# A change to a kernel

A Trainium2 kernel in raw Bass. Each change is traced through the code before it is run; then its result is given, and at the end why.

## The inputs

From the reference program:

~~~python
kernel_name = 'mk_sandwich_d4_jaxref_r8_ea86f2'
~~~

The reference program's inputs, by name, type and shape:

~~~text
L0_attn_x: float32 [8, 512, 128]
L0_attn_wq_w: float32 [128, 128]
L0_attn_wq_b: float32 [128]
L0_attn_wk_w: float32 [128, 128]
L0_attn_wk_b: float32 [128]
L0_attn_wv_w: float32 [128, 128]
L0_attn_wv_b: float32 [128]
L0_attn_wo_w: float32 [128, 128]
L0_attn_wo_b: float32 [128]
L0_attn_qn_w: float32 [8]
L0_attn_kn_w: float32 [8]
L0_ffn_w1_w: float32 [512, 128]
L0_ffn_w1_s: float32 [512]
L0_ffn_w2_w: float32 [512, 128]
L0_ffn_w2_s: float32 [512]
L0_ffn_h1_w: float32 [512, 512]
L0_ffn_h1_s: float32 [512]
L0_ffn_h2_w: float32 [512, 512]
L0_ffn_h2_s: float32 [512]
L0_ffn_w3_w: float32 [128, 512]
L0_ffn_w3_s: float32 [128]
L1_attn_W_qkv: float32 [384, 128]
L1_attn_b_qkv: float32 [384]
L1_ffn_norm_scale: float32 [128]
L1_ffn_gate_w: float32 [32, 128]
L1_ffn_gate_b: float32 [32]
L1_ffn_w1: float32 [32, 256, 128]
L1_ffn_b1: float32 [32, 256]
L1_ffn_w2: float32 [32, 128, 128]
L1_ffn_b2: float32 [32, 128]
L2_attn_norm_in_w: float32 [128]
L2_attn_conv_w: float32 [128, 1, 4]
L2_attn_conv_b: float32 [128]
L2_attn_q_w: float32 [128, 1024]
L2_attn_k_w: float32 [128, 1024]
L2_attn_v_w: float32 [128, 1024]
L2_attn_out_w: float32 [1024, 128]
L2_attn_alpha_w: float32 [128, 1024]
L2_attn_alpha_b: float32 [1024]
L2_attn_beta_w: float32 [128, 16]
L2_attn_beta_b: float32 [16]
L2_attn_head_norm_w: float32 [16, 64]
L2_attn_u1_w: float32 [128, 64]
L2_attn_u1_b: float32 [64]
L2_attn_u2_w: float32 [64, 128]
L2_attn_u2_b: float32 [128]
L2_attn_ff_norm_w: float32 [128]
L2_attn_ff_w1: float32 [128, 512]
L2_attn_ff_w3: float32 [128, 512]
L2_attn_ff_w2: float32 [512, 128]
L2_ffn_ln_w: float32 [128]
L2_ffn_Wg: float32 [128, 8]
L2_ffn_bg: float32 [8]
L2_ffn_W1a: float32 [8, 128, 512]
L2_ffn_b1a: float32 [8, 512]
L2_ffn_W1b: float32 [8, 128, 512]
L2_ffn_b1b: float32 [8, 512]
L2_ffn_W2: float32 [8, 512, 128]
L2_ffn_b2: float32 [8, 128]
L3_attn_Wq: float32 [128, 128]
L3_attn_bq: float32 [128]
L3_attn_Wdown: float32 [128, 32]
L3_attn_bdown: float32 [32]
L3_attn_Wup: float32 [32, 256]
L3_attn_bup: float32 [256]
L3_attn_Wout: float32 [128, 128]
L3_attn_bout: float32 [128]
L3_ffn_Wg: float32 [128, 8]
L3_ffn_gamma: float32 [8, 128]
L3_ffn_beta: float32 [8, 128]
L3_ffn_W1: float32 [8, 128, 512]
L3_ffn_b1: float32 [8, 512]
L3_ffn_W2: float32 [8, 512, 128]
L3_ffn_b2: float32 [8, 128]
~~~

## The kernel

This version passes the check below. Parts that the changes do not touch are left out, as marked.

~~~python
from contextlib import ExitStack
import numpy as np
import concourse.bass as bass
from concourse import mybir
F32 = mybir.dt.float32
I32 = mybir.dt.int32
ALU = mybir.AluOpType
ACT = mybir.ActivationFunctionType
AX = mybir.AxisListType
STAGES = (0, 1, 2, 3, 4, 5, 6, 7)
B, L, D = 8, 512, 128
P = 128
# ... lines 13 to 26 left out
class Core:
    def __init__(self, nc, ctx, A):
        self.nc, self.A = nc, A
        sb = lambda n, s: ctx.enter_context(nc.sbuf_tensor(n, s, F32))
        self.x = sb("x", [P, NT + TB, D])
        self.xn = sb("xn", [P, NT, D])
        self.xT = sb("xT", [P, (B + 1) * L])
        self.ident = sb("ident", [P, P])
        self.beta = sb("beta", [P, B, NT, 2])
        self.mhalf = sb("mhalf", [P, 64])
        self.sems = {}
# ... lines 38 to 43 stand in the diff
    def lasting_sem(self, name):
        if name not in self.sems:
            self.sems[name] = self.ctx.enter_context(self.nc.semaphore(name))
        return self.sems[name]
# ... lines 48 to 51 left out
class Stage:
# ... lines 53 to 56 left out
        core.stage_ctx, core.stage_tag, core.tokens = self.ctx, tag, {}
    def sb(self, name, shape, dt=F32):
        return self.ctx.enter_context(self.c.nc.sbuf_tensor(f"{self.tag}_{name}", shape, dt))
    def load(self, name, shape, group=0):
        t = self.sb(name, shape)
        self.loads.append((t, self.c.A[f"{self.tag}_{name}"], group))
        self.due[group] = self.c.load_counts[group] = self.c.load_counts.get(group, 0) + 16
        return t
    def issue_loads(self, sp):
        for t, src, group in self.loads:
            sp.dma_start(t[:], src).then_inc(self.c.lasting_sem(f"loaded{group}"), 16)
    def wait_loads(self, eng, group=0):
        eng.wait_ge(self.c.lasting_sem(f"loaded{group}"), self.due[group])
# ... lines 70 to 72 left out
    def __init__(self, st, name, eps, rms=False):
        self.st, self.eps, self.rms = st, eps, rms
# ... lines 75 to 108 left out
class Pre:
    def __init__(self, st, inner=None, eps=0.0, gamma=None, both=False, static=False):
        self.st, self.inner, self.gamma, self.both = st, inner, gamma, both
# ... lines 112 to 179 left out
    def pe(self, pe, b):
# ... lines 181 to 184 left out
        for n, src in enumerate(srcs):
# ... lines 186 to 190 left out
            if n == len(srcs) - 1:
                pe.drain().then_inc(self.y_free, 1)
    def act(self, a, b):
# ... lines 194 to 202 left out
        if self.both:
            a.drain().then_inc(self.t_free, 1)
            a.wait_ge(self.t_ready, 1)
            a.sem_clear(self.t_ready)
        a.activation(c.xT[:, bass.ds(b * L, L)], c.ps[7][:], ACT.Identity, scale=scale).then_inc(self.xT_ready, 1)
        a.drain().then_inc(self.t_free, 1)
class Post:
    def __init__(self, st):
        self.st = st
# ... lines 212 to 224 left out
def stage_ffn0(core):
    st = Stage(core, "f0")
# ... lines 227 to 243 left out
    with nc.Block() as block:
        @block.sync
        def _(sp):
            st.issue_loads(sp)
            sp.wait_ge(core.lasting_sem("zeros_ready"), 1)
            for xs, n in zip(core.xs, ROWS):
                for r in range(0, n, P * NT):
                    m = min(P * NT, n - r)
                    sp.dma_start(xs[r:r + m, :].rearrange("(p t) d -> p t d", p=P),
                                 core.xn[:, 0:m // P, :]).then_inc(core.lasting_sem("zeroed"), 16)
        @block.gpsimd
        def _(g):
            ch = Chain(g, core.lasting_sem("pool_chain"))
# ... lines 257 to 265 left out
        def _(pe):
# ... lines 267 to 281 left out
            with pe.Fori(0, B) as b:
                for m in range(1, HC):
                    up(m, c.xT[:, bass.ds(b * L, L)])
                for n, w in enumerate((h1, h2)):
# ... lines 286 to 295 left out
                    pe.drain().then_inc(h_free[n], 1)
# ... lines 297 to 310 left out
                pe.drain().then_inc(h_free[2], 1)
# ... lines 312 to 321 left out
        def _(a):
# ... lines 323 to 326 left out
            def silu(m):
# ... lines 328 to 333 left out
                a.drain().then_inc(free[i], 1)
            pre.act(a, 0)
            silu(0)
            with a.Fori(0, B) as b:
                for m in range(1, HC):
                    silu(m)
                for n, sc in enumerate((g1, g2)):
                    a.wait_ge(h_free[n + 1], 1)
                    a.sem_clear(h_free[n + 1])
                    for m in range(HC):
# ... lines 344 to 347 left out
                        a.drain().then_inc(free[m], 1)
# ... lines 349 to 359 left out
        def _(v):
            ch = Chain(v, core.lasting_sem("dve_chain"))
# ... lines 362 to 368 left out
            def gated(m):
# ... lines 370 to 376 left out
                d = v.drain()
# ... lines 378 to 421 left out
        self.sb = [-(-((n * L * topk + E * (blk - 1)) // blk) // self.BPS) for n in batches]
# ... lines 423 to 460 left out
def stage_routed(core, tag, inner, eps, residual, kind):
    st = Stage(core, tag)
    c, nc = core, core.nc
    s = lambda name: core.lasting_sem(f"{tag}_{name}")
    pl = PLANS[tag]
    E, K, FC, BLK, BPS, SB, G, RING, WR = pl.E, pl.topk, pl.FC, pl.blk, pl.BPS, pl.SB, pl.G, pl.ring, pl.wring
# ... lines 467 to 498 left out
        nb, c1 = st.sb("bias", [P, WR, BPS, 2]), st.sb("c1", [P, 1])
# ... lines 500 to 512 left out
    T_, Y_, R_, C_ = 4, 5, 6, 7
    xs = [c.xs[g][0:pl.sb[g] * L, :] for g in range(G)]
    os = [nc.dram_tensor(f"{tag}_rows_out{g}", (pl.sb[g] * L, D), F32, kind="Internal").ap() for g in range(G)]
# ... lines 516 to 541 left out
    with nc.Block() as block:
        @block.sync
        def _(sp):
            st.issue_loads(sp)
            def weights(k):
                g = pl.group(k)
                q = (k - pl.k0[g]) * BPS
                sp.wait_ge(map_ready, g + 1)
                if k >= WR:
                    sp.wait_ge(d_ps, (k - WR + 1) * FC)
                e = nc.values_load_multi_w_load_instructions(bmap[g][0:1, q:q + BPS], engines=(mybir.EngineType.SP,),
                                                             min_val=0, max_val=E - 1)[1]
                for j in range(BPS):
                    sp.dma_start(w[:, k % WR * BPS + j, :],
                                 c.A[f"{tag}_w"][bass.ds(e[j], 1), :, :].rearrange("o p n -> p (o n)")).then_inc(w_in[k % WR], 16)
            def rows_in(k):
                g = pl.group(k)
                r = (k - pl.k0[g]) * L
                sp.wait_ge(scattered[g], 16 * tiles[g] * K)
                if k >= RING:
                    sp.wait_ge(x_ps, k - RING + 1)
                sp.dma_start(xg[:, k % RING], xs[g][r:r + L, :].rearrange("(p t) d -> p t d", p=P)).then_inc(x_in[k % RING], 16)
# ... lines 564 to 573 left out
        def _(g):
            ch = Chain(g, core.lasting_sem("pool_chain"))
# ... lines 576 to 582 left out
            def gather(i, j, tile):
                n = j * TB + tile
                for k in range(K):
                    g.indirect_dma_start(out=back[:, n, k, :], out_offset=None, in_=os[i],
                                         in_offset=bass.IndirectOffsetOnAxis(ap=idx[i][:, n, k:k + 1], axis=0)).then_inc(got[j], 16)
# ... lines 588 to 745 left out
        def _(a):
            def turned(b, early=False):
# ... lines 748 to 751 left out
                a.activation(xTs[:, b % 2, :], c.ps[bank], ACT.Identity, scale=1.0 if relu else gamma[:, 0:1]).then_inc(xT_ready, 1)
# ... lines 753 to 778 left out
            def front(u):
                k, m, i = u // FC, u % FC, u % DEPTH
                a.wait_ge(a_ps, u + 1)
                if relu:
                    if u >= DEPTH:
                        a.wait_ge(d_ps, u - DEPTH + 1)
                    for j in range(BPS):
                        r = a.activation(h[:, i, cols(j)], c.ps[u % 4][:, cols(j)], ACT.Relu,
                                         bias=w[:, k % WR * BPS + j, pl.BA + m:pl.BA + m + 1])
# ... lines 788 to 792 left out
                if silu:
                    for j in range(BPS):
                        r = a.activation(ta[:, i, cols(j)], c.ps[bank][:, cols(j)], ACT.Silu,
                                         bias=w[:, k % WR * BPS + j, pl.BA + m:pl.BA + m + 1])
# ... lines 797 to 804 left out
                a.drain()
                a.activation(tc[:, i, :], ta[:, i, :], ACT.Sigmoid, scale=-1.702, bias=c1[:]).then_inc(ta_ready, 1)
# ... lines 807 to 851 left out
        def _(v):
            ch = Chain(v, core.lasting_sem("dve_chain"))
# ... lines 854 to 998 left out
            v.wait_ge(core.lasting_sem("zeroed"), 16 * core.zeroing)
# ... lines 1000 to 1067 left out
H, HD = 16, 8
# ... lines 1069 to 1074 left out
def stage_attn0(core):
    st = Stage(core, "a0")
# ... lines 1077 to 1102 left out
    def half(h):
        return slice(h * (P // 2), (h + 1) * (P // 2))
    with nc.Block() as block:
# ... lines 1106 to 1109 left out
        def _(g):
            ch = Chain(g, core.lasting_sem("pool_chain"))
# ... lines 1112 to 1331 left out
        def _(v):
            ch = Chain(v, core.lasting_sem("dve_chain"))
# ... lines 1334 to 1433 left out
def stage_attn1(core):
    st = Stage(core, "a1")
# ... lines 1436 to 1441 left out
    xn, xT = st.sb("xn", [P, 2, TB, D]), st.sb("xT", [P, 2, L])
# ... lines 1443 to 1453 left out
    with nc.Block() as block:
# ... lines 1455 to 1458 left out
        def _(g):
            ch = Chain(g, core.lasting_sem("pool_chain"))
# ... lines 1461 to 1470 left out
        def _(pe):
# ... lines 1472 to 1478 left out
            def queries(b):
                pe.wait_ge(xT_ready, b + 1)
                pe.matmul(c.ps[3][:], wq[:], xT[:, b % 2, :], start=True, stop=True).then_inc(q_ps, 1)
            def keys(b):
                pe.matmul(c.ps[2][:], wk[:], xT[:, b % 2, :], start=True, stop=True).then_inc(k_ps, 1)
# ... lines 1484 to 1547 left out
        def _(a):
            def copy_input(b):
                a.wait_ge(xT_ps, b + 1)
                a.activation(xT[:, b % 2, :], c.ps[7][:], ACT.Copy).then_inc(xT_ready, 1)
            def queries(b):
                a.wait_ge(q_ps, b + 1)
                a.activation(q[:], c.ps[3][:], ACT.Identity, bias=bq[:]).then_inc(q_ready, 1)
            def keys(b):
                a.wait_ge(k_ps, b + 1)
                a.activation(k[:], c.ps[2][:], ACT.Identity, bias=bk[:]).then_inc(k_ready, 1)
# ... lines 1558 to 1582 left out
        def _(v):
            ch = Chain(v, core.lasting_sem("dve_chain"))
# ... lines 1585 to 1644 left out
def stage_attn3(core):
    st = Stage(core, "a3")
# ... lines 1647 to 1659 left out
    xn, xT = st.sb("xn", [P, TB, D]), st.sb("xT", [P, L])
# ... lines 1661 to 1688 left out
    with nc.Block() as block:
# ... lines 1690 to 1693 left out
        def _(g):
            ch = Chain(g, core.lasting_sem("pool_chain"))
# ... lines 1696 to 1739 left out
        def _(pe):
# ... lines 1741 to 1748 left out
            def project(b):
# ... lines 1750 to 1752 left out
                pe.matmul(c.ps[3][0:LAT, :], wd[:], xT[:], start=True, stop=True).then_inc(lat_ps, 1)
# ... lines 1754 to 1762 left out
            def score_sums(n):
# ... lines 1764 to 1771 left out
                pe.drain().then_inc(qk_read, 1)
            def value_sums(n):
# ... lines 1774 to 1782 left out
                pe.drain().then_inc(pv_read, 1)
                if t == TB - 1:
                    pe.drain().then_inc(o_ps, 1)
# ... lines 1786 to 1817 left out
        def _(a):
            st.wait_loads(a)
            def input_norm(b):
# ... lines 1821 to 1823 left out
                for t in range(TB):
                    r = a.activation(xn[:, t, :], c.x[:, b * TB + t, :], ACT.Identity, scale=rstd[:, b % 2, t:t + 1],
                                     bias=shift[:, b % 2, t:t + 1])
                r.then_inc(xn_ready, 1)
            def copy_input(b):
                a.wait_ge(x_ps, b + 1)
                a.activation(xT[:], c.ps[3][:], ACT.Copy).then_inc(xT_ready, 1)
            def copy_latent(b):
                a.wait_ge(lat_ps, b + 1)
                a.activation(lat[:], c.ps[3][0:LAT, :], ACT.Identity, bias=bd[:]).then_inc(lat_ready, 1)
# ... lines 1834 to 1870 left out
        def _(v):
            ch = Chain(v, core.lasting_sem("dve_chain"))
# ... lines 1873 to 1881 left out
            def rotate(b):
# ... lines 1883 to 1892 left out
                half = HD // 2
# ... lines 1894 to 1907 left out
            def centre(n):
# ... lines 1909 to 1913 left out
                v.drain().then_inc(s_read, 1)
# ... lines 1915 to 1975 left out
DH, NPAIR = 64, 8
CH = 64
NC = L // CH
LEVELS = 6
KCONV = 4
# ... lines 1981 to 2003 stand in the diff
        @block.sync
        def _(sp):
            st.issue_loads(sp)
        @block.gpsimd
        def _(g):
            ch = Chain(g, core.lasting_sem("pool_chain"))
# ... lines 2010 to 2017 left out
        def _(pe):
# ... lines 2019 to 2026 left out
            def betas(b):
# ... lines 2028 to 2033 left out
                for u in range(NC):
                    for h in range(2):
                        r = pe.matmul(c.psum[h * DH:(h + 1) * DH, 6 + i, u * NPAIR:(u + 1) * NPAIR],
# ... lines 2037 to 2050 stand in the diff
            a.wait_ge(hp_zero, 1)
            a.sem_clear(hp_zero)
            def conv_in(b):
                i = b % 2
                a.wait_ge(t_ready[i], 1)
                a.sem_clear(t_ready[i])
                a.activation(hp[:, i, pad:], c.ps[4 + i], ACT.Identity, scale=gamma[:]).then_inc(hp_ready[i], 1)
            def silu(b):
                i = b % 2
# ... lines 2060 to 2073 stand in the diff
            ch.reset()
            st.wait_loads(v)
            def first(b):
                n1.dve_stats(v, ch, rows_of(b))
# ... lines 2078 to 2094 left out
            def betas(b):
# ... lines 2096 to 2098 left out
                r = v.tensor_tensor(bt[:, b * NC:(b + 1) * NC, :], c.ps[6 + i][:, 0:NC * NPAIR].rearrange("p (u a) -> p u a", u=NC),
                                    bb[:].unsqueeze(1).broadcast_to((P, NC, NPAIR)), ALU.add)
# ... lines 2101 to 2118 left out
            v.drain().then_inc(b_ready, 1)
    st.ctx.close()
def stage_delta(core):
    st = Stage(core, "e")
    c, nc, s = core, core.nc, core.sem
    load = st.load
    HC = CH // 2
    low = load("low", [P, LEVELS, HC])
    lowi = st.sb("lowi", [P, LEVELS, HC], I32)
    eye = load("eye", [P, CH])
    eyei = st.sb("eyei", [P, CH], I32)
    ow = load("ow", [P, NPAIR, D])
    hnw = load("hnw", [P, NPAIR])
    ones, hm = st.sb("ones", [P, DH]), st.sb("headmask", [P, 2])
    half_power = st.sb("half_power", [P, 16])
    W, hs = st.sb("w", [P, WCOLS]), st.sb("hs", [P, L])
    sq, kn, kqn, kdn = st.sb("sq", [P, 2, L]), st.sb("kn", [P, L]), st.sb("kqn", [P, 2, L]), st.sb("kdn", [P, 2, L])
    al, be, tail, tailn = st.sb("al", [P, L]), st.sb("be", [P, L]), st.sb("tail", [P, L]), st.sb("tailn", [P, L])
    k, kd, kdH, tH = st.sb("k", [P, L]), st.sb("kd", [P, 2, L]), st.sb("kdH", [P, 2, L]), st.sb("tH", [P, TB])
    N = st.sb("N", [P, LEVELS - 1, L])
    T, TT0, TT, TTH = (st.sb(n, [P, L]) for n in ("T", "TT0", "TT", "TTH"))
    Z, ZX, TX, NA = st.sb("Z", [P, NC, HC]), st.sb("ZX", [P, TB, CH]), st.sb("TX", [P, TB, CH]), st.sb("NA", [P, TB, CH])
    AT, ATX = st.sb("AT", [P, L]), st.sb("ATX", [P, TB, 4, CH])
    ket, bvn, bv = st.sb("ket", [P, NC, DH]), st.sb("bvn", [P, NC, DH]), st.sb("bv", [P, NC, DH])
    owp = st.sb("owp", [P, D])
    S, U = st.sb("S", [P, DH]), st.sb("U", [P, 2, DH])
    y, ysq = st.sb("y", [P, L]), st.sb("ysq", [P, L])
    ssb, rk = st.sb("ssb", [P, 2, TB, 2]), st.sb("rk", [P, TB, 2])
    rq = [st.sb(f"rq{n}", [P, 2 * TB]) for n in range(3)]
    su, sums = st.sb("su", [P, TB, 2]), st.sb("sums", [P, 4 * TB])
# ... lines 2149 to 2155 stand in the diff
    d_ps, at_free, gr0_ps, gr_ps, gr_fwd, gr_free = s("diag_ps"), s("AT_free"), s("gram0_ps"), s("gram_ps"), s("gram_seen"), s("gram_free")
    n_ready, lv_ready = s("N_ready"), s("scaled_ready")
    z_ps, z_ready = [s(f"Z{h}_ps") for h in range(2)], [s(f"Z{h}_ready") for h in range(2)]
# ... lines 2159 to 2165 left out
    Z_, T_, G_, H_, O_, Q_, K_, X_ = range(8)
    LAST = B * NPAIR
    UNROLL = 13
    def half(h):
        return slice(h * DH, (h + 1) * DH)
    def chunk(u):
        return slice(u * CH, (u + 1) * CH)
# ... lines 2173 to 2178 left out
    def tails(l, of=tail):
        if l == 0:
            return al[:]
# ... lines 2182 to 2188 left out
    eyes = eye[:].unsqueeze(1).broadcast_to((P, NC, CH))
    with nc.Block() as block_:
        @block_.sync
# ... lines 2192 to 2201 stand in the diff
        def _(g):
            ch = Chain(g, core.lasting_sem("pool_chain"))
            ch.reset()
# ... lines 2205 to 2217 left out
            def hidden(i):
                g.tensor_copy(hs[:], c.xT[:, bass.ds((i % B) * L, L)]).then_inc(hs_ready, 1)
# ... lines 2220 to 2224 left out
            def gated_queries():
                g.wait_ge(al_ready, 1)
                g.sem_clear(al_ready)
                return g.tensor_tensor(kdn[:, 1, :], kqn[:, 1, :], al[:], ALU.mult)
            def gated_keys():
                g.wait_ge(kq_ready, 1)
                g.sem_clear(kq_ready)
                return g.tensor_tensor(kdn[:, 0, :], kqn[:, 0, :], al[:], ALU.mult)
# ... lines 2233 to 2256 left out
            with g.Fori(0, LAST + 1) as i:
# ... lines 2258 to 2270 left out
                g.tensor_copy(owp[:], ow[:, bass.ds(((i + LAST - 1) % LAST) // B, 1), :].rearrange("p o d -> p (o d)"))
# ... lines 2272 to 2295 left out
        def _(pe):
# ... lines 2297 to 2356 left out
            def cross_z():
                pe.wait_ge(t_ready, 1)
                pe.sem_clear(t_ready)
                for t in range(TB):
                    for h in range(2):
                        r = pe.matmul(c.psum[half(h), Z_, chunk(t)], NA[half(h), t, :], T[half(h), chunk(2 * t)], start=True, stop=True)
                r.then_inc(zx_ps, 1)
            def cross_t():
# ... lines 2365 to 2368 left out
                for t in range(TB):
                    for h in range(2):
                        r = pe.matmul(c.psum[half(h), Z_, chunk(TB + t)], ZX[half(h), t, :], TTH[half(h), chunk(2 * t + 1)],
                                      start=True, stop=True)
                r.then_inc(tx_ps, 1)
            def solve(t):
# ... lines 2375 to 2380 left out
                for h in range(2):
                    pe.matmul(c.psum[half(h), H_, P:P + DH], TTH[half(h), chunk(2 * t)], bv[half(h), 2 * t, :], start=True, stop=True)
                for h in range(2):
                    pe.matmul(c.psum[half(h), H_, P + DH:2 * P], TX[half(h), t, :], bv[half(h), 2 * t, :], start=True, stop=False)
                for h in range(2):
                    r = pe.matmul(c.psum[half(h), H_, P + DH:2 * P], TTH[half(h), chunk(2 * t + 1)], bv[half(h), 2 * t + 1, :],
                                  start=False, stop=True)
                r.then_inc(u_ps, 1)
            def state_and_output(t):
                pe.wait_ge(u_ready, 1)
                pe.sem_clear(u_ready)
                if t + 1 < TB:
                    for n in range(2):
                        for h in range(2):
                            r = pe.matmul(c.psum[half(h), H_, 2 * P:2 * P + DH], ket[half(h), 2 * t + n, :], U[half(h), n, :],
                                          start=(n == 0), stop=(n == 1))
                    r.then_inc(s_ps, 1)
                for h in range(2):
                    pe.matmul(c.psum[half(h), O_, block(t)], U[half(h), 0, :], ATX[half(h), t, 0:2, :],
                              start=(t == 0), stop=False, skip_group_check=True)
                for h in range(2):
                    r = pe.matmul(c.psum[half(h), O_, chunk(2 * t + 1)], U[half(h), 1, :], ATX[half(h), t, 2, :],
# ... lines 2403 to 2405 left out
            def from_state(t):
# ... lines 2407 to 2411 left out
                for n in range(2):
                    for h in range(2):
                        r = pe.matmul(c.psum[half(h), H_, chunk(n)], kdH[half(h), 0, chunk(2 * t + n)], S[half(h), :],
                                      start=True, stop=True)
                r.then_inc(p_ps, 1)
                for h in range(2):
                    pe.matmul(c.psum[half(h), O_, block(t)], S[half(h), :], kdH[half(h), 1, block(t)],
                              start=True, stop=False, skip_group_check=True)
            def project_q():
# ... lines 2421 to 2424 left out
                pe.matmul(c.ps[Q_][:], W[:, 0:P], hs[:], start=True, stop=True)
            def project_k():
                pe.matmul(c.ps[K_][:], W[:, P:2 * P], hs[:], start=True, stop=True).then_inc(qk_ps, 1)
            def sums_by_head(of, at, t, done):
                for bank, other in ((X_, 0), (K_, 1)):
                    for h in range(2):
                        a = 1 - h if other else h
                        r = pe.matmul(c.psum[half(a), bank, 2 * at:2 * at + 2], of[half(h), chunk(2 * t + a)], hm[half(h), :],
# ... lines 2433 to 2435 left out
            def square_sums():
                pe.wait_ge(sq_ready, 1)
                pe.sem_clear(sq_ready)
# ... lines 2439 to 2449 stand in the diff
                for h in range(2):
                    r = pe.matmul(c.psum[half(h), X_, :], ones[:], sq[:, h, :], start=True, stop=True)
                r.then_inc(rk_ps, 1)
# ... lines 2453 to 2464 stand in the diff
                    sums_by_head(ysq, t, t, sy_ps if t + 1 == TB else None)
            def output():
                pe.wait_ge(sums_read, 1)
                pe.sem_clear(sums_read)
                pe.wait_ge(bv_read, 1)
                pe.sem_clear(bv_read)
                for t in range(TB):
                    for h in range(2):
                        r = pe.matmul(c.ps[Q_ + h][:, block(t)], y[half(h), block(t)],
                                      owp[half(h), :], start=True, stop=True)
                r.then_inc(out_ps, 1)
            def keys_by_tokens():
                pe.wait_ge(ks_done, 1)
                pe.sem_clear(ks_done)
                for u in range(NC):
                    for h in range(2):
                        r = pe.matmul(c.psum[half(h), X_, chunk(u)], k[half(h), chunk(u)], eye[half(h), :], start=True, stop=True)
                r.then_inc(ke_ps, 1)
# ... lines 2483 to 2494 stand in the diff
            pe.sem_inc(out_ps, 1)
            pe.sem_inc(ke_ps, 1)
            def step():
# ... lines 2498 to 2517 left out
                state_and_output(1)
                project_k()
                from_state(2)
# ... lines 2521 to 2531 stand in the diff
                z_and_gram(4)
                key_norms()
                state_and_output(3)
# ... lines 2535 to 2541 left out
            with pe.Fori(0, (LAST + 1) // UNROLL):
# ... lines 2543 to 2548 left out
        def _(a):
# ... lines 2550 to 2554 left out
            def squares():
                a.wait_ge(qk_ps, 1)
                a.sem_clear(qk_ps)
                a.activation(sq[:], c.psum[:, Q_:Q_ + 2, :], ACT.Square)
            def raw_qk():
                a.activation(kqn[:, 1, :], c.ps[Q_][:], ACT.Copy)
# ... lines 2561 to 2571 stand in the diff
                a.sem_clear(token)
                if l == 0:
                    a.activation(T[:], c.ps[T_][:], ACT.Copy).then_inc(t_ready, 1)
                else:
                    a.activation(even(T[:], 1 << l), even(c.ps[T_][:], 1 << l), ACT.Copy).then_inc(t_ready, 1)
                    a.drain().then_inc(t_copied, 1)
            def z_copy():
                a.wait_ge(z_ps[0], 1)
                a.sem_clear(z_ps[0])
                a.activation(flat(Z[half(0)]), c.psum[half(1), Z_, 0:NC * HC], ACT.Copy).then_inc(z_ready[0], 1)
            def u_copy():
                a.wait_ge(u_ps, 1)
                a.sem_clear(u_ps)
                a.activation(flat(U), c.ps[H_][:, P:2 * P], ACT.Copy).then_inc(u_ready, 1)
# ... lines 2586 to 2592 stand in the diff
                a.sem_clear(ke_ps)
                a.activation(odd(k[:], 1), odd(kn[:], 1), ACT.Copy).then_inc(k_free, 1)
                a.activation(flat(ket), c.ps[X_][:], ACT.Copy).then_inc(ket_ready, 1)
                a.wait_ge(kd_free, 1)
# ... lines 2597 to 2609 left out
                raw_qk()
                z_copy()
                t_copy(2)
                u_copy()
# ... lines 2614 to 2620 stand in the diff
                a.wait_ge(o_ps, 1)
                a.sem_clear(o_ps)
                a.activation(y[:], c.ps[O_][:], ACT.Copy)
                a.activation(ysq[:], c.ps[O_][:], ACT.Square).then_inc(y_ready, 1)
# ... lines 2625 to 2643 left out
        def _(v):
            ch = Chain(v, core.lasting_sem("dve_chain"))
# ... lines 2646 to 2650 left out
            for h in range(2):
                v.memset(hm[half(h), h:h + 1], 1.0)
# ... lines 2653 to 2655 left out
            v.tensor_tensor(ow[:], ow[:], hnw[:].unsqueeze(2).broadcast_to((P, NPAIR, D)), ALU.mult)
# ... lines 2657 to 2673 left out
            def z_copy():
                v.wait_ge(z_ps[1], 1)
                v.sem_clear(z_ps[1])
                v.tensor_copy(flat(Z[half(1)]), c.psum[half(0), Z_, 0:NC * HC]).then_inc(z_ready[1], 1)
            def transposed(l):
# ... lines 2679 to 2683 left out
                for h in range(2):
                    lo = h * DH
                    r = v.transpose(chunks(TTH[lo:lo + HC, :])[:, :, HC:], chunks(T[lo + HC:lo + DH, :])[:, :, 0:HC])
                r.then_inc(tt_ready, 1)
            def state(t):
                v.wait_ge(s_ps, 1)
                v.sem_clear(s_ps)
                new = c.ps[H_][:, 2 * P:2 * P + DH]
# ... lines 2692 to 2698 left out
            def accumulate(i, h, ts):
                for t in ts:
                    acc = c.xn[:, bass.ds(((i + B - 2) % B) * TB + t, 1), :].rearrange("p o d -> p (o d)")
                    r = v.scalar_tensor_tensor(acc, c.ps[Q_ + h][:, block(t)], su[:, t, h:h + 1], acc, ALU.mult, ALU.add)
                return r
            def sums_in():
                v.wait_ge(ss_ps, 4)
                v.sem_clear(ss_ps)
                ch.link(v.tensor_copy(sums[:], c.ps[K_][:, 0:4 * TB]))
                v.sem_inc(sums_read, 1)
# ... lines 2709 to 2718 left out
                                       c.ident[:].unsqueeze(1).broadcast_to((P, TB, P)),
                                       rk[:, :, h:h + 1].broadcast_to((P, TB, P)), ALU.mult)
            def normed_keys():
# ... lines 2722 to 2730 stand in the diff
                v.wait_ge(bv_moved, 1)
                v.sem_clear(bv_moved)
                v.wait_ge(v_ps, 1)
# ... lines 2734 to 2736 left out
                beta = flat(c.beta[:, :, :, :].rearrange("p a t h -> p a (t h)"))[
                    :, bass.ds(((i % LAST) // B) * B * NC + (i % B) * NC, NC)]
                v.tensor_tensor(bvn[:], c.ps[Q_].rearrange("p (u d) -> p u d", d=DH),
                                beta.unsqueeze(2).broadcast_to((P, NC, DH)), ALU.mult).then_inc(bv_read, 1)
# ... lines 2741 to 2743 left out
            key_scales(1).then_inc(rk_ready, 1)
            normed_keys()
            values(0)
            with v.Fori(0, LAST + 1) as i:
# ... lines 2748 to 2787 left out
                key_scales(1).then_inc(rk_ready, 1)
# ... lines 2789 to 2795 left out
                ch.link(v.scalar_tensor_tensor(sums[:, 0:2 * TB], c.ps[K_][:, 0:2 * TB], 1.0 / DH, rq[0][:], ALU.mult, ALU.add))
                v.sem_inc(sums_read, 1)
                v.scalar_tensor_tensor(su[:].rearrange("p t h -> p (t h)"), c.ps[X_][:, 0:2 * TB], 1.0 / DH,
# ... lines 2799 to 2812 left out
def stage_delta_out(core):
    st = Stage(core, "g")
# ... lines 2815 to 2825 left out
    pair = lambda name: [s(f"{name}{i}") for i in range(2)]
# ... lines 2827 to 2833 left out
    with nc.Block() as block:
# ... lines 2835 to 2838 left out
        def _(g):
            ch = Chain(g, core.lasting_sem("pool_chain"))
# ... lines 2841 to 2947 left out
        def _(a):
            st.wait_loads(a)
            def copy_input(b):
# ... lines 2951 to 2954 left out
                a.drain().then_inc(x_read[i], 1)
            def gate_silu(b):
# ... lines 2957 to 2959 left out
                a.activation(g1[:, i, :], c.ps[2 + i][0:RANK, :], ACT.Silu, bias=u1b[:]).then_inc(g1_ready[i], 1)
# ... lines 2961 to 2977 left out
            a.activation(gs[:].rearrange("p b t d -> p (b t d)"), gs[:].rearrange("p b t d -> p (b t d)"),
                         ACT.Sigmoid).then_inc(gate_ready, 1)
# ... lines 2980 to 2985 left out
        def _(v):
            ch = Chain(v, core.lasting_sem("dve_chain"))
# ... lines 2988 to 2997 left out
            def gate_sum(b):
# ... lines 2999 to 3003 left out
                v.drain().then_inc(g2_read[i], 1)
# ... lines 3005 to 3060 left out
def network(nc, A, out):
    with ExitStack() as ctx:
        core = Core(nc, ctx, A)
        x_loaded, stored = core.lasting_sem("x_loaded"), core.lasting_sem("stored")
        zeros_ready = core.lasting_sem("zeros_ready")
        with nc.Block() as block:
            @block.sync
            def _(sp):
                sp.dma_start(core.x[:, 0:NT, :], A["x"].rearrange("(t p) d -> p t d", p=P)).then_inc(x_loaded, 16)
                sp.dma_start(core.ident[:], A["ident"]).then_inc(x_loaded, 16)
                sp.wait_ge(x_loaded, 32)
# ... lines 3072 to 3078 left out
        with nc.Block() as block:
            @block.sync
            def _(sp):
                sp.dma_start(out.rearrange("(t p) d -> p t d", p=P), core.x[:, 0:NT, :]).then_inc(stored, 16)
                sp.wait_ge(stored, 16)
def kmajor(w):
    k, n = w.shape
    return w.reshape(k // P, P, n).transpose(1, 0, 2)
def columns(v):
    return v.reshape(-1, P).T
def rows(v):
    return np.broadcast_to(v.reshape(1, -1), (P, v.size))
def layout(I):
    A = {"x": I["L0_attn_x"].reshape(B * L, D), "ident": np.eye(P, dtype=np.float32)}
    f = lambda n: I["L0_attn_" + n]
    lag = QB + np.arange(P)[:, None] % QB - np.arange(KW)[None, :]
    early = (np.arange(P)[:, None] < QB) & (np.arange(KW)[None, :] < QB)
    seen = (lag >= 0) & (lag < WIN)
    A.update(a0_wqk=np.concatenate([f("wq_w").T, f("wk_w").T], 1),
             a0_wv=f("wv_w").T.reshape(D, H // 2, 2, HD).transpose(0, 2, 1, 3).reshape(D, 2, D // 2),
             a0_bqk=rows(np.concatenate([f("wq_b"), f("wk_b")])), a0_bvc=np.broadcast_to(f("wv_b")[:, None], (P, P)),
             a0_nw=np.tile(np.stack([f("qn_w"), f("kn_w")], 1), (H, 1)), a0_wo=f("wo_w").T, a0_bo=rows(f("wo_b")),
             a0_headmask=np.tile(np.repeat(np.eye(H // 2, dtype=np.float32), HD, axis=0), (2, 1)),
             a0_window=np.where(np.stack([seen, seen & ~early], 1), 0.0, NEG).astype(np.float32))
    f = lambda n: I["L0_ffn_" + n]
    A.update(f0_w1=f("w1_w").T, f0_w2=f("w2_w").T, f0_s1=columns(f("w1_s")), f0_s2=columns(f("w2_s")),
             f0_g1=columns(f("h1_s")), f0_g2=columns(f("h2_s")), f0_h1=kmajor(f("h1_w").T),
             f0_h2=kmajor(f("h2_w").T), f0_w3=kmajor(f("w3_w").T), f0_s3=rows(f("w3_s")))
    w, bias = I["L1_attn_W_qkv"], I["L1_attn_b_qkv"]
    i = np.arange(P)
    A.update(a1_wq=w[0:D].T, a1_wk=w[D:2 * D].T, a1_wv=w[2 * D:].T, a1_bq=columns(bias[0:D]),
             a1_bk=columns(bias[D:2 * D]), a1_bv=rows(bias[2 * D:]),
             a1_causal=np.where(i[None, :] <= i[:, None], 0.0, NEG).astype(np.float32))
# ... lines 3112 to 3123 stand in the diff
        col = slot // m * 2 * m + m + slot % m
        masks.append(np.arange(P)[:, None] % CH // m == col[None, :] // m - 1)
    A.update(e_hnw=columns(f("head_norm_w").reshape(-1)), e_low=np.stack(masks, 1).astype(np.float32), e_ow=f("out_w").reshape(NPAIR, P, D).transpose(1, 0, 2),
             e_eye=np.tile(np.eye(CH, dtype=np.float32), (2, 1)))
    A.update(g_u1=f("u1_w"), g_u1b=f("u1_b").reshape(RANK, 1), g_u2=f("u2_w"), g_u2b=rows(f("u2_b")),
             g_w1=f("ff_w1"), g_w3=f("ff_w3"), g_w2=kmajor(f("ff_w2")), g_gamma=columns(f("ff_norm_w")))
    f = lambda n: I["L3_attn_" + n]
    up, bup = f("Wup").reshape(LAT, H, 2, HD), f("bup").reshape(H, 2, HD)
    A.update(a3_wq=f("Wq"), a3_bqk=rows(np.stack([f("bq"), bup[:, 0].reshape(D)])).reshape(P, 2, D),
             a3_wd=f("Wdown"), a3_bd=f("bdown").reshape(LAT, 1),
             a3_wkv=up.transpose(0, 2, 1, 3).reshape(LAT, 2 * D), a3_bv=rows(bup[:, 1].reshape(D)),
             a3_wo=f("Wout"), a3_bo=rows(f("bout")))
    inv = (1.0 / 10000.0 ** (np.arange(0, HD, 2, dtype=np.float32) / HD)).astype(np.float32)
    ang = (np.arange(L, dtype=np.float32)[:, None] * inv[None, :]).astype(np.float32)
    tiles = lambda a: a.astype(np.float32).reshape(TB, P, HD).transpose(1, 0, 2)
    A.update(a3_cos=tiles(np.concatenate([np.cos(ang), np.cos(ang)], 1)),
             a3_sin=tiles(np.concatenate([-np.sin(ang), np.sin(ang)], 1)))
    chunks = lambda w: w.reshape(w.shape[0], -1, P, w.shape[2]).transpose(0, 2, 1, 3).reshape(w.shape[0], P, -1)
    def routed(tag, parts, down):
        p = PLANS[tag]
        A[f"{tag}_w"] = np.concatenate(parts, 2)
        A[f"{tag}_wd"] = down.transpose(1, 0, 2)
        A[f"{tag}_tri"] = (i[:, None] < i[None, :]).astype(np.float32)
        A[f"{tag}_thr"] = rows(np.arange(p.most * p.BPS, dtype=np.float32) * p.blk)
        A[f"{tag}_iblk"] = rows(np.arange(max(p.sb) * p.BPS, dtype=np.float32))
    f = lambda n: I["L1_ffn_" + n]
    A.update(m1_gate=f("gate_w").T, m1_gate_b=rows(f("gate_b")), m1_b2=f("b2"), m1_gamma=columns(f("norm_scale")))
# ... lines 3151 to 3153 left out
    A.update(m2_gate=f("Wg"), m2_gate_b=rows(f("bg")), m2_b2=f("b2"), m2_gamma=columns(f("ln_w")))
    routed("m2", [f("W1a"), f("W1b"), chunks(f("b1a")[:, :, None]), chunks(f("b1b")[:, :, None])], chunks(f("W2")))
    f = lambda n: I["L3_ffn_" + n]
    A.update(m3_gate=f("Wg"), m3_gate_b=np.zeros((P, 8), np.float32), m3_b2=f("b2"))
    routed("m3", [f("W1"), chunks(f("b1")[:, :, None]), f("gamma")[:, :, None], f("beta")[:, :, None]], chunks(f("W2")))
    return A
def kernel(**inputs):
# ... lines 3161 to 3163 left out
    arrays = {f"in_{k}": np.ascontiguousarray(a) for k, a in layout({k: np.asarray(a) for k, a in inputs.items()}).items()}
    A = {k[3:]: nc.dram_tensor(k, a.shape, F32, kind="ExternalInput").ap() for k, a in arrays.items()}
    out = nc.dram_tensor("out_0", (B * L, D), F32, kind="ExternalOutput").ap()
    network(nc, A, out)
    r = run_bass_kernel_spmd(nc, [arrays], core_ids=[0])
    return r.results[0]["out_0"].reshape(B, L, D)
~~~

## The check

Each version is built for the chip and then run in the instruction-level simulator with its race detector on. The run must end, and the outputs must be finite and agree with the reference within bounds. A version can fail by a data race, a semaphore race, a deadlock, NaN or inf, wrong values, a read of memory that it has not written, or a refusal by the build. The simulator fills memory that was never written with NaN and refuses most reads of bytes that still belong to an earlier tile. The race detector takes semaphore waits and drains, with what follows from them, as order. Queue order serves between TensorE's matmuls and transposes, except in the row-tile case below; on another engine it does not order a compute instruction's write after an earlier compute instruction's read, whatever the distance. It also counts as data races, when nothing orders them, two engines on one PSUM bank and 32-partition quadrant, reads included; two matmuls from different row tiles of one tiling mode into one bank and quadrant; and two Pool instructions in which different Q7 cores both read or both write the same 16 partitions, the cores being counted from each operand's start partition. A wait on an engine's compute instruction covers its earlier compute instructions. Most reads of SBUF or PSUM bytes last written under another tensor's name are refused, padding included.

## Change 1, to the kernel above

~~~diff
--- before.py
+++ after.py
@@ -38,6 +38,7 @@
         self.load_counts = {}
         self.ctx = ctx
         self.xs = [nc.dram_tensor(f"rows_in{g}", (n, D), F32, kind="Internal").ap() for g, n in enumerate(ROWS)]
+        self.be_rows = nc.dram_tensor("beta_rows", (B * NPAIR, 2 * L), F32, kind="Internal").ap()
         self.zeroing = sum(-(-n // (P * NT)) for n in ROWS)
         self.psum = ctx.enter_context(nc.psum_tensor("psum", [P, 8, L], F32))
         self.ps = [self.psum[:, i, :] for i in range(8)]
@@ -1981,23 +1982,27 @@
 TURNS = B * NPAIR // 2
 DELTA_EPS = 1e-6
 RANK = 64
-WCOLS = 5 * P + 2
+WCOLS = 4 * P + 1
 def stage_delta_in(core):
     st = Stage(core, "d")
     c, nc, s = core, core.nc, core.sem
     gamma, cw, cb = st.load("gamma", [P, 1]), st.load("cw", [P, KCONV]), st.load("cb", [P, 1])
     bw, bb = st.load("betaw", [P, 2 * NPAIR]), st.load("betab", [P, NPAIR])
+    bbr = st.load("betar", [2 * NPAIR, 1])
     n1, n2 = Norm(st, "pre", LN_EPS), Norm(st, "inner", DELTA_EPS, rms=True)
     y1, y2 = st.sb("y1", [P, TB, D]), st.sb("y2", [P, 2, TB, D])
     pad = KCONV - 1
     hp = st.sb("hp", [P, 2, pad + L])
     cv = st.sb("cv", [P, 4, L])
     bt = st.sb("bt", [P, B * NC, NPAIR])
+    br = st.sb("br", [2 * NPAIR, B * L])
     y_ready = [s(f"y{i}_ready") for i in range(2)]
     t_ready, hp_ready = [s(f"turned{i}_ready") for i in range(2)], [s(f"conv_in{i}_ready") for i in range(2)]
     cv_ready, hs_ready = [s(f"conv{i}_ready") for i in range(2)], [s(f"hs{i}_ready") for i in range(2)]
     b_ps, b_ready, b_read = [s(f"beta{i}_ps") for i in range(2)], s("betas_ready"), [s(f"beta{i}_read") for i in range(2)]
     hp_zero = s("hp_zero")
+    br_ps, br_read, br_ready = [s(f"rows{i}_ps") for i in range(2)], [s(f"rows{i}_read") for i in range(2)], s("rows_ready")
+    be_stored = core.lasting_sem("beta_stored")
     def rows_of(b):
         return lambda t: c.x[:, b * TB + t, :]
     with nc.Block() as block:
@@ -2037,14 +2042,23 @@
                                       c.xT[:, b * L + u * CH:b * L + (u + 1) * CH], bw[:, h * NPAIR:(h + 1) * NPAIR],
                                       start=True, stop=True)
                 r.then_inc(b_ps[i], 1)
+            def beta_rows(b):
+                i = b % 2
+                if b >= 2:
+                    pe.wait_ge(br_read[i], 1)
+                    pe.sem_clear(br_read[i])
+                pe.matmul(c.ps[i][0:2 * NPAIR, :], bw[:], c.xT[:, b * L:(b + 1) * L], start=True, stop=True).then_inc(br_ps[i], 1)
             turn(0)
             for b in range(B):
                 if b + 1 < B:
                     turn(b + 1)
                 betas(b)
+                beta_rows(b)
             for i in range(2):
                 pe.wait_ge(b_read[i], 1)
                 pe.sem_clear(b_read[i])
+                pe.wait_ge(br_read[i], 1)
+                pe.sem_clear(br_read[i])
         @block.scalar
         def _(a):
             st.wait_loads(a)
@@ -2060,14 +2074,30 @@
                 a.wait_ge(cv_ready[i], 1)
                 a.sem_clear(cv_ready[i])
                 a.activation(c.xT[:, b * L:(b + 1) * L], cv[:, 2 * i + 1, :], ACT.Silu, bias=cb[:]).then_inc(hs_ready[i], 1)
+            def beta_rows(b):
+                i = b % 2
+                a.wait_ge(br_ps[i], 1)
+                a.sem_clear(br_ps[i])
+                a.activation(br[:, b * L:(b + 1) * L], c.ps[i][0:2 * NPAIR, :], ACT.Identity, bias=bbr[:]).then_inc(br_read[i], 1)
             conv_in(0)
             for b in range(B):
                 if b + 1 < B:
                     conv_in(b + 1)
                 silu(b)
+                if b:
+                    beta_rows(b - 1)
+            beta_rows(B - 1)
+            a.drain()
+            a.activation(br[:], br[:], ACT.Sigmoid).then_inc(br_ready, 1)
+            a.wait_ge(br_ready, 1)
+            a.sem_clear(br_ready)
+            for h in range(2):
+                a.dma_start(c.be_rows[:, h * L:(h + 1) * L].rearrange("(a b) n -> a b n", b=B),
+                            br[h * NPAIR:(h + 1) * NPAIR, :].rearrange("a (b n) -> a b n", b=B)).then_inc(be_stored, 16)
             a.wait_ge(b_ready, 1)
             a.sem_clear(b_ready)
             a.activation(c.beta[:], bt[:].rearrange("p (t h) a -> p a t h", h=2), ACT.Sigmoid)
+            a.wait_ge(be_stored, 32)
         @block.vector
         def _(v):
             ch = Chain(v, core.lasting_sem("dve_chain"))
@@ -2149,7 +2179,8 @@
     w_ready, w_free, hs_ready, hs_free = s("w_ready"), s("w_free"), s("hs_ready"), s("hs_free")
     qk_ps, sq_ready, ss_ps, ss_ready, root_ready = s("qk_ps"), s("sq_ready"), s("ss_ps"), s("ss_ready"), s("root_ready")
     sums_read = s("sums_read")
-    rk_ready, rk_ps, ab_ps, al_ready, be_ready = s("rk_ready"), s("rk_ps"), s("ab_ps"), s("alpha_ready"), s("beta_ready")
+    rk_ready, rk_ps, ab_ps, al_ready = s("rk_ready"), s("rk_ps"), s("ab_ps"), s("alpha_ready")
+    be_ready, be_free, al_read = s("beta_ready"), s("beta_free"), s("alpha_read")
     kq_ready, kq_pe, kd_ready = s("kq_ready"), s("kq_to_pe"), s("kd_ready")
     v_ps, bv_read, bv_moved = s("v_ps"), s("v_read"), s("bv_moved")
     k_free, kd_free, even_ready, kn_free, kd_read = s("k_free"), s("kd_free"), s("even_ready"), s("kn_free"), s("kd_read")
@@ -2192,10 +2223,19 @@
         def _(sp):
             st.issue_loads(sp)
             sp.dma_start(W[:], c.A["e_w"][0:P, :]).then_inc(w_ready, 16)
+            sp.wait_ge(core.lasting_sem("beta_stored"), 32)
+            for h in range(2):
+                sp.dma_start(be[half(h), :], c.be_rows[0:1, h * L:(h + 1) * L].broadcast_to((DH, L))).then_inc(be_ready, 16)
             with sp.Fori(0, LAST + 1) as i:
+                sp.wait_ge(be_free, 1)
+                sp.sem_clear(be_free)
+                for h in range(2):
+                    sp.dma_start(be[half(h), :], c.be_rows[bass.ds((i + 1) % LAST, 1), h * L:(h + 1) * L].broadcast_to((DH, L))).then_inc(be_ready, 16)
                 sp.wait_ge(w_free, 1)
                 sp.sem_clear(w_free)
                 sp.dma_start(W[:], c.A["e_w"][bass.ds((((i + 1) % LAST) // B) * P, P), :]).then_inc(w_ready, 16)
+            sp.wait_ge(be_free, 1)
+            sp.sem_clear(be_free)
             sp.wait_ge(w_free, 1)
             sp.sem_clear(w_free)
         @block_.gpsimd
@@ -2439,11 +2479,8 @@
                 for n in range(2):
                     for t in range(TB):
                         sums_by_head(sq[:, n, :], n * TB + t, t, ss_ps if n * TB + t + 1 == 2 * TB else None)
-            def project_gate(n):
-                if n:
-                    pe.wait_ge(sums_read, 1)
-                    pe.sem_clear(sums_read)
-                pe.matmul(c.ps[Q_ + n][:], W[:, (2 + n) * P:(3 + n) * P], hs[:], start=True, stop=True).then_inc(ab_ps, 1)
+            def project_gate():
+                pe.matmul(c.ps[Q_][:], W[:, 2 * P:3 * P], hs[:], start=True, stop=True).then_inc(ab_ps, 1)
             def key_norms():
                 pe.wait_ge(rk_ready, 1)
                 pe.sem_clear(rk_ready)
@@ -2453,12 +2490,14 @@
             def project_v():
                 for u in range(NC):
                     for h in range(2):
-                        r = pe.matmul(c.psum[half(h), Q_, chunk(u)], hs[:, chunk(u)], W[:, 4 * P + h * DH:4 * P + (h + 1) * DH],
+                        r = pe.matmul(c.psum[half(h), Q_, chunk(u)], hs[:, chunk(u)], W[:, 3 * P + h * DH:3 * P + (h + 1) * DH],
                                       start=True, stop=True)
                 r.then_inc(v_ps, 1)
             def head_sums():
                 pe.wait_ge(kq_pe, 1)
                 pe.sem_clear(kq_pe)
+                pe.wait_ge(sums_read, 1)
+                pe.sem_clear(sums_read)
                 pe.wait_ge(y_ready, 1)
                 pe.sem_clear(y_ready)
                 for t in range(TB):
@@ -2483,12 +2522,15 @@
             project_q()
             project_k()
             square_sums()
-            project_gate(0)
-            project_gate(1)
+            project_gate()
             key_norms()
             pe.wait_ge(kq_pe, 1)
             pe.sem_clear(kq_pe)
+            pe.wait_ge(sums_read, 1)
+            pe.sem_clear(sums_read)
             pe.matmul(c.ps[T_][:], W[:, 0:P], hs[:], start=True, stop=True)
+            pe.wait_ge(al_read, 1)
+            pe.sem_clear(al_read)
             project_v()
             pe.wait_ge(bv_read, 1)
             pe.sem_clear(bv_read)
@@ -2521,11 +2563,10 @@
                 z_and_gram(2)
                 square_sums()
                 t_step(2)
-                project_gate(0)
+                project_gate()
                 solve(2)
                 z_and_gram(3)
                 state_and_output(2)
-                project_gate(1)
                 from_state(3)
                 t_step(3)
                 solve(3)
@@ -2561,11 +2602,8 @@
                 a.activation(kn[:], c.ps[K_][:], ACT.Copy).then_inc(sq_ready, 1)
             def gate_alpha():
                 a.wait_ge(ab_ps, 1)
-                a.activation(al[:], c.ps[Q_][:], ACT.Sigmoid, bias=W[:, 5 * P:5 * P + 1]).then_inc(al_ready, 1)
-            def gate_beta():
-                a.wait_ge(ab_ps, 2)
                 a.sem_clear(ab_ps)
-                a.activation(be[:], c.ps[K_][:], ACT.Sigmoid, bias=W[:, 5 * P + 1:5 * P + 2]).then_inc(be_ready, 1)
+                a.activation(al[:], c.ps[Q_][:], ACT.Sigmoid, bias=W[:, 4 * P:4 * P + 1]).then_inc(al_ready, 1)
             def t_copy(l):
                 token = t_ps if l else t0_ready
                 a.wait_ge(token, 1)
@@ -2586,7 +2624,7 @@
             squares()
             raw_qk()
             gate_alpha()
-            gate_beta()
+            a.drain().then_inc(al_read, 1)
             a.sem_inc(bv_moved, 1)
             with a.Fori(0, LAST + 1) as i:
                 a.wait_ge(ke_ps, 1)
@@ -2614,7 +2652,6 @@
                 gate_alpha()
                 z_copy()
                 t_copy(3)
-                gate_beta()
                 u_copy()
                 z_copy()
                 a.activation(flat(bv), flat(bvn), ACT.Copy).then_inc(bv_moved, 1)
@@ -2722,9 +2759,10 @@
                 v.wait_ge(rk_ps, 1)
                 v.sem_clear(rk_ps)
                 ch.link(v.tensor_tensor(kn[:], kn[:], c.ps[X_][:], ALU.mult))
-                v.wait_ge(be_ready, 1)
+                v.wait_ge(be_ready, 32)
                 v.sem_clear(be_ready)
                 ch.link(v.scalar_tensor_tensor(kqn[:, 0, :], kn[:], -1.0, be[:], ALU.mult, ALU.mult))
+                v.sem_inc(be_free, 1)
                 v.sem_inc(kq_pe, 1)
                 v.sem_inc(kq_ready, 1)
             def values(i):
@@ -3112,12 +3150,12 @@
     f = lambda n: I["L2_attn_" + n]
     A.update(d_gamma=columns(f("norm_in_w")), d_cw=f("conv_w").reshape(D, KCONV), d_cb=columns(f("conv_b")),
              d_betaw=f("beta_w").reshape(D, NPAIR, 2).transpose(0, 2, 1).reshape(D, 2 * NPAIR),
-             d_betab=np.repeat(f("beta_b").reshape(NPAIR, 2).T, DH, axis=0))
+             d_betab=np.repeat(f("beta_b").reshape(NPAIR, 2).T, DH, axis=0),
+             d_betar=f("beta_b").reshape(NPAIR, 2).T.reshape(2 * NPAIR, 1))
     pair = lambda w: w.reshape(w.shape[0], NPAIR, P).transpose(1, 0, 2)
-    each = lambda w: np.repeat(w.reshape(-1, 2 * NPAIR), DH, axis=1)
     perchan = lambda v: v.reshape(NPAIR, P, 1)
-    A["e_w"] = np.concatenate([pair(f("q_w")), pair(f("k_w")), pair(f("alpha_w")), pair(each(f("beta_w"))),
-                               pair(f("v_w")), perchan(f("alpha_b")), perchan(each(f("beta_b")))], 2).reshape(NPAIR * P, WCOLS)
+    A["e_w"] = np.concatenate([pair(f("q_w")), pair(f("k_w")), pair(f("alpha_w")),
+                               pair(f("v_w")), perchan(f("alpha_b"))], 2).reshape(NPAIR * P, WCOLS)
     slot = np.arange(CH // 2)
     masks = []
     for m in (1 << l for l in range(LEVELS)):
~~~

### Trace

**Step 1: the hunks in order.**
- `Core.__init__`: new DRAM tensor `be_rows` (64, 1024).
- `stage_delta_in`: `WCOLS` 642 to 513. New load `bbr` [16, 1], tile `br` [16, 4096], semaphores `br_ps`, `br_read`, `br_ready`, and lasting `beta_stored`.
- PE of that stage: `beta_rows(b)` into banks 0 and 1, partitions 0 to 15, and two more final waits.
- ACT: evacuation into `br`, a sigmoid in place, two stores to `be_rows`, a last wait.
- `stage_delta`: new `be_free`, `al_read`. SP fills `be` by DMA, once before its loop and once per trip.
- PE: the gate into `K_` goes. The `sums_read` wait moves to `head_sums` and the prologue. `project_v` reads `W` from column 3P. The prologue waits `al_read`.
- ACT: `gate_beta` goes; `gate_alpha` clears `ab_ps` and takes its bias at 4P.
- DVE: `be_ready` at 32, then `be_free`.
- `layout`: `d_betar` added, the beta columns dropped from `e_w`.

**Step 2: are the shapes and operands legal?** `bw[:]` is [128, 16] and the moving operand [128, 512], so the output is [16, 512] fp32, exactly one 2 KiB bank. `c.ps[i][0:2 * NPAIR, :]` starts at partition 0, as do `br` and `bbr`. The slice `br[8:16]` starts at partition 8, but only a DMA uses it. `br` takes 16 KiB per partition. The printed tiles of `Core` come to about 55 KiB and those of this stage to under 40, far from the 208 KiB the Trainium skill's SBUF page gives as usable.

**Step 3: is `xT` ready for `beta_rows`, and are its banks free?** `silu(b)` increments `hs_ready[i]`. The start of PE `betas` is left out, but its matmuls read the same `c.xT` columns just before `beta_rows(b)` on the same queue. The printed bank users here are 4+i and 6+i; any use of 0 and 1 in unseen lines cannot be judged.

For bank 0: b=0 writes without a wait, b=2, 4, 6 wait `br_read[0]`, and the closing loop takes one more. That is four waits for the four increments of ACT (b=0, 2, 4, 6). Parity 1 is alike. The clear of `br_ps[i]` precedes the activation that raises `br_read[i]`, and only after that can the next matmul raise `br_ps[i]`.

**Step 4: can the two queues block each other?** ACT runs conv_in(0); then conv_in(1), silu(0); then conv_in(2), silu(1), beta_rows(0). PE runs turn(0), turn(1), betas(0), rows(0), turn(2), betas(1), rows(1). For b=2, PE rows(2) needs ACT rows(0), which stands after silu(1) and needs only PE rows(0). At b=7, ACT does silu(7), rows(6), then rows(7). PE rows(7) needs ACT rows(5), which lies in trip 6. ACT `beta_rows(b - 1)` needs PE work that follows silu(b-1), already issued. No cycle shows.

**Step 5: the sigmoid and the stores.** `a.drain()` stands between the eight writers of `br` and the in-place sigmoid. ACT then waits `br_ready` before its DMAs, so they do not rely on issue order. The closing `a.wait_ge(be_stored, 32)` is the total of both DMAs, and `br` is released after it. SP of the next stage waits on the same 32 before its first read of `be_rows`.

**Step 6: is the row order right?** Columns of `d_betaw` are ordered h*8 + a, and `betar` is transposed the same way. The store sends partition h*8+a, columns (b, n), to row a*8+b, half h. In the turns, `W` uses `turn // B` and `hs` uses `i % B`, so turn = a*8+b. Row 0 is loaded first, then `(i + 1) % LAST`; trip 30 loads row 31 and trip 64 loads row 1, in step with `W`. `half(h)` gets head h, matching what the removed `each` repeated.

**Step 7: do `be_ready` and `be_free` balance?** SP issues 1 + 65 = 66 pairs. DVE runs `normed_keys` once before its loop and, if once per trip as the `kq_pe` handshake needs, 66 times in all. Each run waits 32 and clears before `be_free`, so no later increment meets the clear. SP consumes 65 in the loop and one after. `ch.link` closes the read of `be` before `v.sem_inc(be_free, 1)`; its body is left out, but `kq_pe` stands on it in the same way here. `be_free(i)` needs only the data of turn i, so SP's waiting on it before `w_free` holds nothing that turn needs.

**Step 8: what did the removed `project_gate(1)` wait protect?** `sums_in` reads `K_`; the next printed PE writer of `K_` is `head_sums`, which now waits `sums_read`. The second increment of `sums_read` follows the DVE read of the sums that `head_sums` produces, so it comes after that clear, and `output` takes it. The prologue has its own wait. Two increments meet two waits per step.

**Step 9: what did the removed `be_ready` from ACT protect?** It also told DVE, and through `kq_pe` PE, that `gate_alpha` had read `Q_` and the bias in `W`. Without it, does `project_v` overwrite `Q_` too early? In the prologue, `a.drain().then_inc(al_read, 1)` after `gate_alpha` and the PE wait before `project_v` close it. In a step, ACT's later `u_copy` raises `u_ready`, which `state_and_output(3)` waits for, and `y_ready` in `head_sums` is later still. A wait on those covers the earlier `gate_alpha`. `project_v`'s place in the step is left out; it must follow a wait that covers `gate_alpha`'s read for its `Q_` use to fit.

DVE's writes of `kn` and `kqn` still follow ACT's copies through `sq_ready`, PE and `rk_ps`. `ab_ps` is cleared before `al_read` or `u_ready`, hence before the next gate matmul.

**Step 10: the packed weights.** 3·128 + 128 + 1 = 513, equal to `WCOLS`. `project_v` reads 384 to 511 and `gate_alpha` column 512. `each` has no remaining printed use.

**Step 11: weighing.** No fault follows from the printed lines. The riskiest access is `project_v` overwriting `Q_` against ACT's `gate_alpha` read, closed by `al_read` in the prologue and `u_ready` in the step. Next is the refill of `be`, closed by `be_free`. The forecast is a pass, with the remaining doubt in the unseen lines of `step` and of the chain.

Verdict before the run: it passes the check (chance of passing: 83 in 100).

### Result

The version passed the check. It also gave the right result on a Trainium2 chip.

## Why change 1 passed

A near version failed with a data race:

~~~text
RaceCondition: Single-core race (core 0)
WRITE(e_k) without proper synchronization with prior op READ(d_br) that updates beta_stored to 16, but this WRITE only waited on beta_stored >= 0 since its last clear or decrement (16 increments before that are not counted). The prior op is SDMA packets on HWDGE queue of Activation (qActDynamicHW) engines 0,1,2,3,4,5,6,7 (#56 on engine 0).
Prior Instruction I-18176 : ACT DMACopy out=[dt.float32@beta_rows_set:[[1024, 64], [1, 1], [1, 512]]] in=[dt.float32@d_br_set:[[4096, 8], [512, 8], [1, 512]]] queue=qActDynamicHW mode=Copy oob_is_err=True cce_op=AluOpType.bypass single_packet=False ant_dge_precooked=False  update:S[beta_stored]+=16
[cut]
~~~

From that version to this one:

~~~diff
--- before.py
+++ after.py
@@ -2098,4 +2098,5 @@
             a.sem_clear(b_ready)
             a.activation(c.beta[:], bt[:].rearrange("p (t h) a -> p a t h", h=2), ACT.Sigmoid)
+            a.wait_ge(be_stored, 32)
         @block.vector
         def _(v):
@@ -2180,5 +2181,5 @@
     sums_read = s("sums_read")
     rk_ready, rk_ps, ab_ps, al_ready = s("rk_ready"), s("rk_ps"), s("ab_ps"), s("alpha_ready")
-    be_ready, be_free = s("beta_ready"), s("beta_free")
+    be_ready, be_free, al_read = s("beta_ready"), s("beta_free"), s("alpha_read")
     kq_ready, kq_pe, kd_ready = s("kq_ready"), s("kq_to_pe"), s("kd_ready")
     v_ps, bv_read, bv_moved = s("v_ps"), s("v_read"), s("bv_moved")
@@ -2529,4 +2530,6 @@
             pe.sem_clear(sums_read)
             pe.matmul(c.ps[T_][:], W[:, 0:P], hs[:], start=True, stop=True)
+            pe.wait_ge(al_read, 1)
+            pe.sem_clear(al_read)
             project_v()
             pe.wait_ge(bv_read, 1)
@@ -2622,4 +2625,5 @@
             raw_qk()
             gate_alpha()
+            a.drain().then_inc(al_read, 1)
             a.sem_inc(bv_moved, 1)
             with a.Fori(0, LAST + 1) as i:
~~~

The place most likely to break is the lifetime of `br`. It belongs to `stage_delta_in`, and `st.ctx.close()` releases it, yet two DMAs issued from ACT read it into `c.be_rows`. They are asynchronous: ACT goes on after issuing them. The next stage's only printed wait on `beta_stored` is SP's `sp.wait_ge(core.lasting_sem("beta_stored"), 32)`, which holds back SP, its loads of `be` and what waits for those loads, not every engine that writes a tile placed where `br` was.

The near version lacks `a.wait_ge(be_stored, 32)`. It also lacks the `al_read` lines, but those guard `Q_` in the prologue and are not what the message reports. The message names the pair: WRITE(e_k) against READ(d_br) by I-18176, an ACT DMACopy, with the write having waited only on `beta_stored >= 0`. `e_k` is the `k` tile of `stage_delta`, so the overlap is reuse of freed SBUF bytes.

With the line, ACT ends its part of the block only after 32, which is two increments of 16 and so both stores in full. The Trainium skill's DMA page states that only the full count means that all data has landed. The need to order a new tile's write after the old tile's DMA read is the message's rule.

In the kernel before the change there was no `br` and no such store, so `e_k` had no DMA read to meet there. The version with the line passed in the simulator and gave the right result on the chip.

The trace in hindsight. The forecast was right. Step 5 decided it: it counts both stores into `a.wait_ge(be_stored, 32)` and notes that `br` is released after it, which is the access that the near version's message names. Step 11 nevertheless ranks `Q_` and `be` as the riskiest and leaves `br` out.

Recounted: 66 pairs of `be` loads, 513 weight columns, and four `br_read` waits per parity agree with the code.

Step 3 left other users of banks 0 and 1 open, step 7 assumed one `normed_keys` per trip and the body of `ch.link`, and step 9 left the place of `project_v` in the step open. The pass settles these for the checker.

To carry over. When a change adds a DMA that reads a stage-scoped tile, check that a wait for its full completion count stands before the tile is released; a later wait on the consuming queue orders the data, not the reuse of the source bytes by other engines.
